# A change to a kernel

A Trainium2 kernel in Tile for eight cores. Each change is traced through the code before it is run; then its result is given, and at the end why.

## The inputs

From the reference program:

~~~python
kernel_name = 'mk_macaron_d1_jaxref_r8_39ad1c'
~~~

The reference program's inputs, by name, type and shape, before any split over the cores:

~~~text
L0_attn_x: bfloat16 [2, 1024, 128]
L0_attn_Wq: bfloat16 [128, 128]
L0_attn_Wk: bfloat16 [128, 128]
L0_attn_Wv: bfloat16 [128, 128]
L0_attn_Wb: bfloat16 [128, 4]
L0_attn_qc_w: bfloat16 [128, 4]
L0_attn_kc_w: bfloat16 [128, 4]
L0_attn_vc_w: bfloat16 [128, 4]
L0_attn_fir_s: bfloat16 [4, 32, 3]
L0_attn_fir_l: bfloat16 [4, 32, 31]
L0_attn_gW1: bfloat16 [640, 64]
L0_attn_gb1: bfloat16 [64]
L0_attn_gW2: bfloat16 [64, 4]
L0_attn_gb2: bfloat16 [4]
L0_attn_temp: bfloat16 [4]
L0_attn_eps_floor: bfloat16 [4, 4]
L0_attn_onorm_w: bfloat16 [32]
L0_attn_Wo: bfloat16 [128, 128]
L0_ffn_gate_w: bfloat16 [128, 8]
L0_ffn_gate_b: bfloat16 [8]
L0_ffn_w1: bfloat16 [8, 128, 512]
L0_ffn_b1: bfloat16 [8, 512]
L0_ffn_w2: bfloat16 [8, 512, 128]
L0_ffn_b2: bfloat16 [8, 128]
~~~

## The kernel

This version passes the check below. Parts that the changes do not touch are left out, as marked.

~~~python
import contextlib
import ml_dtypes
import numpy as np
import concourse.bass as bass
from concourse.libnrt import CoreAddress, get_dma_mask_from_physical, logical_to_physical_core_id
from concourse import mybir
from concourse.kernels.custom_comms.mesh import tile_mesh_allgather_device
A = mybir.ActivationFunctionType
O = mybir.AluOpType
X = mybir.AxisListType.X
f32 = mybir.dt.float32
bf = mybir.dt.bfloat16
GROUPS = [list(range(8))]
HALO = 33
NT = 256 + HALO
ND = 1
NM = 8 - ND
PDT = f32
def input_shard_spec():
    return {}
def _consts():
    i = np.arange(128)
    ident = np.eye(128)
    jj = i[:, None] % 32
    cc = np.arange(32)[None, :]
    c64 = np.arange(64)[None, :]
    blk = (i[:, None] % 64) // 32 == c64 // 32
# ... lines 28 to 33 left out
    for k in range(384):
        br, kind = k // 96, (k % 96) // 32
        if kind == 0:
            mean[k, br] = 1.0 / 32
        else:
            ind[k, br, kind - 1, :] = 1.0
    ind = ind.reshape(3, 128, 32).transpose(1, 0, 2).reshape(128, 96)
# ... lines 41 to 47 left out
    for e in range(8):
        ee[e, e, :] = 1.0
    p0 = 1.0 * (jj == cc)
    cb = np.concatenate([ident, mmask, amask, p0, headm, ind, mean, sm], 1)
    ce = np.concatenate([ee[:8].reshape(8, 1024), np.tile(np.arange(8)[:, None] / 16.0, (1, 128))], 1)
    cr = np.concatenate([i[:64, None] == i[None, :] % 32, i[:64, None] == i[None, :] % 64], 1)
    cf = np.concatenate([ident, np.tile(np.arange(8)[None] / 16.0, (128, 1))], 1)
# ... lines 55 to 61 left out
def kernel(tc, ins, outs):
# ... lines 63 to 65 left out
    V, S, G, PE, SP = nc.vector, nc.scalar, nc.gpsimd, nc.tensor, nc.sync
# ... lines 67 to 73 left out
    with st:
# ... lines 75 to 77 left out
        def T(shape, dt, name):
            return sb.tile(shape, dt, name=name)
        def PS(name, dt=f32, tag="b", bufs=None):
            bufs = bufs or (3 if tag in "bh" else 2)
            return ps.tile([128, 512 if dt == f32 else 1024], dt, name=name, tag=tag, bufs=bufs)
        def after(i):
            return tc.issue_after(i.ins)
        NCB = cb_np.shape[1]
        NCF = cf_np.shape[1]
# ... lines 87 to 100 left out
        def ldw1(eng, e0, e1):
            eng.dma_start(out=w1[:, e0:e1, :], in_=W1[e0:e1].rearrange("e d h -> d e h"))
        def ldw2(eng, e0, e1):
            eng.dma_start(out=w2[:, e0:e1].rearrange("p e c d -> p e (c d)"), in_=W2[e0:e1].rearrange("e (p c) d -> p e (c d)", c=4))
        pid = SP.partition_id()
        vpid = V.partition_id()
        S.dma_start(out=cf[:], in_=cfd[:, :])
        S.dma_start(out=gwb[:], in_=ins["L0_ffn_gate_w"][:, :])
        S.dma_start(out=b1z[:8, :], in_=ins["L0_ffn_b1"][:, :])
        ldw1(S, 0, 2)
        S.dma_start(out=gbb[:], in_=ins["L0_ffn_gate_b"][:].unsqueeze(0))
        xin = T([128, 3, 128], bf, "xin")
        V.memset(xin[:, 2, :], 0.0)
        SP.dma_start(out=xin[:, 0:2, :], in_=x[bass.ds(pid * 256, 256), :].rearrange("(p n) d -> p n d", p=128))
        SP.dma_start(out=xin[:HALO, 2, :], in_=x[bass.ds(((pid + 7) % 8) * 256 + 223, HALO), :])
        cw = T([128, 3, 4], bf, "cw")
        wqkv = T([128, 3, 128], bf, "wqkv")
        for k, n in enumerate("qkv"):
            SP.dma_start(out=cw[:, k, :], in_=ins["L0_attn_" + n + "c_w"][:, :])
        ldw1(SP, 2, 4)
        for k, n in enumerate("qkv"):
            SP.dma_start(out=wqkv[:, k, :], in_=ins["L0_attn_W" + n][:, :])
        ee = T([128, 9, 128], bf, "ee")
        G.memset(ee[:], 0.0)
        SP.dma_start(out=ee[:8].rearrange("p a b -> p (a b)"), in_=ced[:, :])
        SP.dma_start(out=b2[:8, :], in_=ins["L0_ffn_b2"][:, :])
        ldw1(SP, 4, 8)
        ldw2(SP, 0, 4)
        ldw2(SP, 4, 8)
        cr = T([64, 256], bf, "cr")
        SP.dma_start(out=cb[:], in_=cbd[:, :])
        core = T([128, 8], f32, "core")
        SP.dma_start(out=core[:], in_=cored[bass.ds(pid, 1), :, :].rearrange("o p k -> p (o k)"))
        off = [0]
        def cut(n, rows=128):
            ap = cb[:rows, off[0] : off[0] + n]
            off[0] += n
            return ap
# ... lines 139 to 154 left out
        wb = T([128, 4], bf, "wb")
        SP.dma_start(out=fw[:, 0:3], in_=ins["L0_attn_fir_s"][:, :, :].rearrange("h d k -> (h d) k"))
        SP.dma_start(out=fw[:, 3:34], in_=ins["L0_attn_fir_l"][:, :, :].rearrange("h d k -> (h d) k"))
        gw1x = T([128, 64], bf, "gw1x")
        gw1s = T([128, 3, 64], bf, "gw1s")
        gw1b = T([32, 4, 64], bf, "gw1b")
        gW1 = ins["L0_attn_gW1"]
        SP.dma_start(out=gw1s[:], in_=gW1[128:512, :].rearrange("(n p) k -> p n k", p=128))
        SP.dma_start(out=gw1b[:], in_=gW1[512:640, :].rearrange("(r d) k -> d r k", d=32))
        SP.dma_start(out=gw2s[:], in_=ins["L0_attn_gW2"][:, :])
        SP.dma_start(out=cr[:], in_=crd[:, :])
        SP.dma_start(out=rowb[:, 0:64], in_=ins["L0_attn_gb1"][:].unsqueeze(0))
        SP.dma_start(out=rowb[:, 64:68], in_=ins["L0_attn_gb2"][:].unsqueeze(0))
        SP.dma_start(out=rowb[:, 68:72], in_=ins["L0_attn_temp"][:].unsqueeze(0))
        SP.dma_start(out=rowb[:, 72:88], in_=ins["L0_attn_eps_floor"][:, :].rearrange("h r -> (h r)").unsqueeze(0))
        SP.dma_start(out=rowb[:, 88:120], in_=ins["L0_attn_onorm_w"][:].unsqueeze(0))
        SP.dma_start(out=gw1x[:], in_=gW1[0:128, :])
        SP.dma_start(out=wb[:], in_=ins["L0_attn_Wb"][:, :])
        wo = T([128, 128], bf, "wo")
        SP.dma_start(out=wo[:], in_=ins["L0_attn_Wo"][:, :])
        eps5 = T([128, 1], f32, "eps5")
        V.memset(eps5[:], 1e-5)
# ... lines 177 to 190 left out
        def dum(n, N=512, tag="b"):
            pwm = PS("pwm", tag=tag)
            for _ in range(n):
                i = PE.matmul(pwm[:, 0:N], lhsT=hot[:, 0:128], rhs=hot[:, 0:N], start=True, stop=True)
            return i
# ... lines 196 to 233 left out
        def ffn(nm, xt, nt, acc, fin=None, mid=None):
            C_ = [0, 128, 256][:nt]
            N = 256 + (HALO if nt == 3 else 0)
            M = 128 * nt
            f1 = nt == 3
            B8 = [128, nt, 8]
            ptr = PS(nm + "ptr", bf if f1 else f32, tag="g")
            xf = T([128, M], f32, nm + "xf")
            pl = PS(nm + "pl", tag="g")
# ... lines 243 to 246 left out
            def tr(t):
                PE.transpose(ptr[:, C_[t] : C_[t] + 128], xt[:, t, :], identb[:] if f1 else identf)
            def gate(t):
                PE.matmul(pl[:, 8 * t : 8 * t + 8], lhsT=xf[:, C_[t] : C_[t] + 128], rhs=gw[:], start=True, stop=True)
            def norm(t):
                V.tensor_scalar(xq[:, t, :], xt[:, t, :], mv[:, t, 0:1], rs[:, t : t + 1], op0=O.subtract, op1=O.mult)
                P = min(128, N - C_[t])
                PE.transpose(ptq[:, C_[t] : C_[t] + P], xq[:P, t, :], identb[:P, :P])
            def logit(t):
                V.scalar_tensor_tensor(lg[:, t, :], pl[:, 8 * t : 8 * t + 8], rs[:, t : t + 1], gb[:], op0=O.mult, op1=O.add)
# ... lines 257 to 259 left out
            if f1:
# ... lines 261 to 298 left out
                dum(3)
            else:
                mv, rs = layernorm(nm, [(xt[:, t, :], 128) for t in range(nt)], nt)
                with after(lnp[-1]):
# ... lines 303 to 327 left out
            for c in range(4):
                if c == 3:
                    if f1:
                        dum(2, tag="h")
                        folds1(0)
                        folds1(1)
                    else:
                        dum(3, 256, tag="h")
                    for t in range(nt):
# ... lines 337 to 350 left out
            def mask(e):
                V.scalar_tensor_tensor(xm[:, e, :], pmk[:, :N], (ND + e) / 16.0, xb[:], op0=O.is_equal, op1=O.mult)
            for e in range(2):
                mask(e)
            for c in range(4):
                p1m.append(PS(nm + "p1m", tag="b" if c < 3 else "h"))
                PE.matmul(p1m[c][:, :N], lhsT=b1c[:, c, :], rhs=selT[:, :N], start=True, stop=False)
            den = T(B8, f32, nm + "den")
# ... lines 359 to 399 left out
            def accum(p2s, ts, e0, e1):
                for e in range(e0, e1):
                    for p2, t in zip(p2s, ts):
                        ap = p2[:, 128 * (e - e0) : 128 * (e - e0) + 128]
                        if t == 1 and e in ((1, 2, 3) if f1 else (1, 2, 3, 4)):
                            yh = sb.tile([128, 128], f32, name=nm + "yh", tag="yh", bufs=4)
# ... lines 406 to 408 left out
                            side.append(yh)
                        else:
                            dst = fin if fin is not None and e == 7 else acc
                            V.scalar_tensor_tensor(dst[:, t, :], ap, wg[:, t, e : e + 1], acc[:, t, :], op0=O.mult, op1=O.add)
            pb2 = PS(nm + "pb2", tag="g")
            p2 = PS(nm + "p2", tag="h")
# ... lines 415 to 421 left out
            for k, (a, b) in enumerate(((1, 3), (3, 5), (5, 7), (7, 8))):
                tags = (["h", "g"], ["b"] * 2, ["h"] * 2, ["b"] * 2)[k]
                q = [PS(nm + "p2", tag=tags[t]) for t in range(2)]
                tt = (1, 0) if k == 2 and not f1 else (0, 1)
                for c, t in [(c, t) for c in range(4) for t in range(2)] if k == 0 else [(c, t) for t in tt for c in range(4)]:
                    PE.matmul(q[t][:, 0 : 128 * (b - a)], lhsT=h[:, c, C_[t] : C_[t] + 128], rhs=w2[:, a:b, c, :], start=c == 0, stop=c == 3)
                if k == 2 and f1:
# ... lines 429 to 472 left out
        def folds0():
            for k in range(3):
                G.tensor_tensor(dg[:, 4 * k : 4 * k + 4], identb[:].unsqueeze(1).broadcast_to([128, 4, 128]), cw[:, k, :].unsqueeze(2).broadcast_to([128, 4, 128]), op=O.mult)
        cwx = T([128, 3, 512], bf, "cwx")
        def folds1(k):
            pk = PS("pfold", tag="h")
            PE.matmul(pk[:], lhsT=ones, rhs=dg[:, 4 * k : 4 * k + 4, :].rearrange("p a b -> p (a b)"), start=True, stop=True)
            S.activation(cwx[:, k, :], pk[:], A.Copy)
            G.tensor_tensor(wf[:, :, k, :], cwx[:, k, :].rearrange("p (a b) -> p a b", a=4), wqkv[:, k, :].unsqueeze(1).broadcast_to([128, 4, 128]), op=O.mult)
        def foldfd(a, b):
            G.tensor_tensor(fd[:, a:b], identb[:].unsqueeze(1).broadcast_to([128, b - a, 128]), fw[:, a:b].unsqueeze(2).broadcast_to([128, b - a, 128]), op=O.mult)
        wse = T([32, 64], bf, "wse")
        wde = T([4, 2, 64], bf, "wde")
        def folds2r():
            G.tensor_copy(rowd[:, 0, :].rearrange("p (a b) -> p a b", a=2), rowb[:, 0:64].unsqueeze(1).broadcast_to([1, 2, 64]))
            G.tensor_copy(rowd[:, 1, :].rearrange("p (a b) -> p a b", a=4), rowb[:, 88:120].unsqueeze(1).broadcast_to([1, 4, 32]))
            G.tensor_copy(gw1d[:], gw1x[:].unsqueeze(1).broadcast_to([128, 2, 64]))
# ... lines 490 to 508 left out
        def folds2a():
            pst, pso = pss_
            S.activation(wse[:], pst[:32, 256:320], A.Copy)
            S.activation(wde[:].rearrange("p a b -> p (a b)"), pst[:4, 320:448], A.Copy)
            S.activation(wbm[:], pst[:, 0:256].rearrange("p (a b) -> p a b", a=4), A.Copy)
            S.activation(sm4[:, 0:30], pso[:, 0:30], A.Copy)
        def folds2e():
            V.tensor_scalar(rt[:], sm4[:, 4:8], 0.2, 10.0, op0=O.max, op1=O.min)
            V.reciprocal(rt[:], rt[:])
            G.tensor_tensor(wbd[:, 3], wbm[:, 3:4, :].broadcast_to([128, 4, 64]), headm.unsqueeze(2).broadcast_to([128, 4, 64]), op=O.mult)
# ... lines 519 to 533 left out
        def mid0():
            folds0()
        def mid2():
            folds2r()
            foldfd(8, 17)
            foldfd(17, 26)
            foldfd(26, 34)
        def mid1():
            foldfd(0, 8)
        with tc.manual_schedule(engines={mybir.EngineType.PE, mybir.EngineType.Pool, mybir.EngineType.DVE}):
# ... lines 544 to 550 left out
            xnb = T([128, 3, 128], bf, "xnb")
            pa = PS("pa", bf)
            pah = PS("pah", bf)
            xT = T([128, NT], bf, "xT")
            for t in range(2):
                V.tensor_scalar(xnb[:, t, :], x1[:, t, :], mv[:, t, 0:1], rs[:, t : t + 1], op0=O.subtract, op1=O.mult)
                PE.transpose(pa[:, 128 * t : 128 * t + 128], xnb[:, t, :], ident)
            V.tensor_scalar(xnb[:HALO, 2, :], xh, mv[:HALO, 2, 0:1], rs[:HALO, 2:3], op0=O.subtract, op1=O.mult)
            PE.transpose(pah[:, 0:HALO], xnb[:HALO, 2, :], ident[:HALO, :HALO])
            dum(1)
            V.tensor_copy(xT[:, HALO:].rearrange("c (p n) -> c n p", n=2), pa[:, 0:256].rearrange("c (n p) -> c n p", n=2))
            V.tensor_scalar(xT[:, 0:HALO], pah[:, 0:HALO], core[:, 0:1], None, op0=O.mult)
            folds2e()
        def hold(ap):
            pwm = PS("pwm")
            n = ap.shape[-1]
            PE.matmul(pwm[:, 0:n], lhsT=identf, rhs=ap, start=True, stop=True)
        def zero(p, n):
            PE.matmul(p[:, 0:n], lhsT=warm[:, 0:128], rhs=warm[:, 0:n], start=True, stop=False, skip_group_check=True)
        def hb(ap):
            return ap.unsqueeze(2).broadcast_to([128, 4, 32])
        def hv(ap):
            return ap.rearrange("p (h d) -> p h d", h=4)
        def hv2(ap):
            return ap.rearrange("p t (h d) -> p t h d", h=4)
        def hb2(ap):
            return ap.unsqueeze(3).broadcast_to([128, 2, 4, 32])
        H4 = [slice(32 * h, 32 * h + 32) for h in range(4)]
        DG = [(r, (r + k) % 4) for k in range(4) for r in range(4)]
        with tc.manual_schedule(engines={mybir.EngineType.PE, mybir.EngineType.DVE, mybir.EngineType.Activation, mybir.EngineType.Pool}):
            NV = NT - 3
# ... lines 582 to 612 left out
            def fir(n):
                for j in range(taps[0], min(34, taps[0] + n)):
                    if j < 3:
                        PE.matmul(pf[:, 0:256], lhsT=fd[:, j, :], rhs=vT[:, 28 + j : 284 + j], start=j == 0, stop=j == 2)
                    else:
                        PE.matmul(pf[:, 256:512], lhsT=fd[:, j, :], rhs=vT[:, j - 3 : j + 253], start=j == 3, stop=j == 33)
                taps[0] = min(34, taps[0] + n)
# ... lines 620 to 646 left out
            for q, src in enumerate((kn, kb)):
# ... lines 648 to 650 left out
                if not q:
                    S.activation(kkT[:, q].rearrange("p b c -> p (b c)"), pk[:, 0:256], A.Copy)
                else:
                    V.tensor_copy(kkT[:, q].rearrange("p b c -> p (b c)"), pk[:, 0:256])
            fir(3)
            def xpand(E, dst, src):
                E.tensor_tensor(dst, src.unsqueeze(2).broadcast_to([128, 4, 4, 32]), headm.unsqueeze(1).unsqueeze(3).broadcast_to([128, 4, 4, 32]), op=O.mult)
            stt = T([128, 2, 4, 2, 4], f32, "stt")
            G.memset(stt[:], 1.0)
# ... lines 660 to 666 left out
            for h in range(4):
# ... lines 668 to 678 left out
                if h == 0:
                    zc = T([128, 2, 2, 64], bf, "zc")
                    S.activation(zc[:], pgv, A.Copy)
                    G.tensor_tensor(z0[:, :, :, h, :], zc[:], mm, op=O.mult)
                else:
                    V.tensor_tensor(z0[:, :, :, h, :], pgv, mm, op=O.mult)
            for t in range(2):
# ... lines 686 to 696 left out
            def gatmm(h):
                pgat[h] = PS("pgat", tag="b" if h else "h")
                for t in range(2):
                    PE.matmul(pgat[h][:, 128 * t : 128 * t + 128], lhsT=kkT[H4[h], 0, t, :], rhs=qT[H4[h], t, :], start=True, stop=True, tile_position=(32 * h, 0))
            def gat(h):
                pav = pgat[h][:, 0:256].rearrange("p (t d) -> p t d", t=2)
                V.tensor_tensor(amx[:, :, h, :], pav, amask.unsqueeze(1).broadcast_to([128, 2, 128]), op=O.mult)
# ... lines 704 to 708 left out
            for k in range(5):
                if k < 4:
                    for t in range(2):
# ... lines 712 to 714 left out
                        pmv = pm[:, 0:512].rearrange("p (a h d) -> p a h d", a=2, h=4)
                        for a in range(2 if k < 3 else 1):
                            for h in range(4):
                                for r in range(2):
# ... lines 719 to 721 left out
                        elif t == 0:
                            V.tensor_copy(zn[:], pmv)
                        else:
                            S.activation(zn[:], pmv, A.Copy)
                for t in range(2):
# ... lines 727 to 730 left out
                    if t == 0 and k == 4:
                        V.tensor_copy(yb[t][k + 1][:], pyv[t])
                    else:
                        S.activation(yb[t][k + 1][:], pyv[t], A.Copy)
                if k < 4:
# ... lines 736 to 748 left out
            for t in range(2):
# ... lines 750 to 752 left out
                if t == 0:
                    V.tensor_scalar(an[t][:].rearrange("p a b -> p (a b)"), pA[:, 0:128], -1.0, None, op0=O.mult)
                else:
                    al = S.activation(an[t][:].rearrange("p a b -> p (a b)"), pA[:, 0:128], A.Copy, scale=-1.0)
            pw_ = PS("pw_")
# ... lines 758 to 784 left out
            def red(t, k):
                src = (bsq, br)[k][:, t, 0:2, :].rearrange("p r (h d) -> p r h d", h=4)
                V.tensor_reduce(stt[:, t, 0:2, k, :], src, axis=X, op=(O.add, O.max)[k])
# ... lines 788 to 791 left out
                PE.matmul(pSv[:, t, 0:32], lhsT=ident, rhs=p0, start=False, stop=False, skip_group_check=True)
            for r in range(4):
                for t in range(2):
                    for h in range(4):
                        PE.matmul(pSv[H4[h], t, 32:64], lhsT=knx[:, t, h, r, :], rhs=uw[t][:, h, 0, :], start=False, stop=False, skip_group_check=True)
                for t in range(2):
                    for h in range(4):
                        if r == 0:
                            PE.matmul(pSv[H4[h], t, 0:32], lhsT=an[t][H4[h], r, :], rhs=p0[H4[h], :], start=False, stop=False, tile_position=(32 * h, 32 * h), skip_group_check=True)
                        else:
                            PE.matmul(pSv[H4[h], t, :], lhsT=an[t][H4[h], r, :], rhs=sk[r][H4[h], t, :], start=False, stop=r == 3, tile_position=(32 * h, 32 * h), skip_group_check=True)
                V.tensor_copy(sk[r + 1][:], pSv)
                n = 2 if r < 3 else 1
                G.tensor_tensor(sbd[r + 1][:, 0:n], sk[r + 1][:, 0:n, 32:64].unsqueeze(2).broadcast_to([128, n, 4, 32]), headm.unsqueeze(1).unsqueeze(3).broadcast_to([128, n, 4, 32]), op=O.mult)
                fill(r)
                if r == 0:
                    for t in range(2):
                        for k in range(2):
                            PE.transpose(pbr[:, 256 * t + 128 * k : 256 * t + 128 * k + 128], brT[:, k, 128 * t : 128 * t + 128], ident)
                    S.activation(br[:, :, 0:2, :], pbr[:, 0:512].rearrange("p (t k c) -> p t k c", t=2, k=2), A.Copy)
                    S.activation(bsq[:, :, 0:2, :], br[:, :, 0:2, :], A.Square)
                if r == 1:
                    V.tensor_tensor(qh[:].rearrange("p a b -> p (a b)"), qT[:].rearrange("p a b -> p (a b)"), pw_[:, 0:256], op=O.subtract)
                if r == 2:
                    red(0, 1)
            s4 = sk[4]
            p1T = T([128, 32], bf, "p1T")
            V.transpose(p1T[:], s4[:, 1, 0:32])
            pmsg = PS("pmsg")
            zero(pmsg, 64)
            PE.matmul(pmsg[:, 32:64], lhsT=ident, rhs=s4[:, 1, 32:64], start=False, stop=False, skip_group_check=True)
            for h in range(4):
                PE.matmul(pmsg[H4[h], 0:32], lhsT=s4[H4[h], 0, 0:32], rhs=p1T[H4[h], :], start=False, stop=True, tile_position=(32 * h, 32 * h), skip_group_check=True)
                PE.matmul(pmsg[H4[h], 32:64], lhsT=p1T[H4[h], :], rhs=s4[H4[h], 0, 32:64], start=False, stop=True, tile_position=(32 * h, 32 * h), skip_group_check=True)
            mine = T([128, 64], bf, "mine")
            V.tensor_copy(mine[:], pmsg[:, 0:64])
            red(1, 1)
            red(0, 0)
            red(1, 0)
            V.tensor_scalar(stt[:, :, :, 0, :], stt[:, :, :, 0, :], 1.0 / 32, 1e-8, op0=O.mult, op1=O.max)
            tile_mesh_allgather_device(tc, ev[:, 3:11, :], mine[:], "R P F -> S P R F", replica_groups=GROUPS)
            prt = PS("prt")
            prv = prt[:, 0:256].rearrange("p (t c) -> p t c", t=2)
            for t in (1, 0):
                PE.matmul(prv[:, t, 0:32], lhsT=ident, rhs=qh[:, t, 0:32], start=True, stop=True)
            for t in (1, 0):
                for r in range(1, 4):
                    for h in range(4):
                        PE.matmul(prv[H4[h], t, H4[r]], lhsT=sk[r][H4[h], t, 0:32], rhs=qh[H4[h], t, H4[r]], start=True, stop=True, tile_position=(32 * h, 32 * h))
            rT = T([128, 2, 128], bf, "rT")
            r1b = T([128, 128], bf, "r1b")
            S.activation(r1b[:], prv[:, 1, :], A.Copy)
            S.activation(rT[:, 0, :], prv[:, 0, :], A.Copy)
            for t in range(2):
                for r in range(1, 4):
                    PE.matmul(ptk[H4[r], t, :], lhsT=qh[:, t, H4[r]], rhs=sbd[r][:, t].rearrange("p a b -> p (a b)"), start=False, stop=False, skip_group_check=True)
            for t in range(2):
                for r in range(1, 4):
                    PE.matmul(pot_[:, t, H4[r]], lhsT=sbd[r][:, t].rearrange("p a b -> p (a b)"), rhs=qh[:, t, H4[r]], start=False, stop=False, skip_group_check=True)
            s4q = sbd[4][:, 0].rearrange("p a b -> p (a b)")
            PE.matmul(pot_[:, 1, :], lhsT=s4q, rhs=r1b[:], start=False, stop=False, skip_group_check=True)
            PE.matmul(ptk[:, 1, :], lhsT=r1b[:], rhs=s4q, start=False, stop=False, skip_group_check=True)
            pr1 = PS("pr1")
            for h in range(4):
                PE.matmul(pr1[H4[h], 0:128], lhsT=s4[H4[h], 0, 0:32], rhs=r1b[H4[h], :], start=True, stop=True, tile_position=(32 * h, 32 * h))
            S.activation(rT[:, 1, :], pr1[:, 0:128], A.Copy)
            S.activation(stt[:, :, :, 0, :], stt[:, :, :, 0, :], A.Sqrt)
            for r, hf in ((0, 0), (0, 1), (1, 0)):
                PE.matmul(pg_[hf], lhsT=wbd[:, r, 2 * hf : 2 * hf + 2, :].rearrange("p a b -> p (a b)"), rhs=brT[:, r, :], start=False, stop=False, skip_group_check=True)
            pss = PS("pss")
            for t in range(2):
                PE.transpose(pss[:32, 128 * t : 128 * t + 128], stt[:, t].rearrange("p a b c -> p (a b c)"), identf)
            PE.matmul(pg_[1], lhsT=wbd[:, 1, 2:4, :].rearrange("p a b -> p (a b)"), rhs=brT[:, 1, :], start=False, stop=False, skip_group_check=True)
            stT = T([32, 256], bf, "stT")
            S.activation(stT[:], pss[:32, 0:256], A.Copy)
            def wstm(hf):
                PE.matmul(pg_[hf], lhsT=wst[:, 2 * hf : 2 * hf + 2, :].rearrange("p a b -> p (a b)"), rhs=stT[:], start=False, stop=False, skip_group_check=True)
            em = T([128, 3, 64], bf, "em")
            V.tensor_tensor(em[:], ev[:, bass.ds(vpid, 3), :], core[:, 1:4].unsqueeze(2).broadcast_to([128, 3, 64]), op=O.mult)
            sj = em[:, 0, 32:64]
            for j in range(2):
                px = PS("px")
                PE.matmul(px[:, 0:32], lhsT=ident, rhs=em[:, j + 1, 32:64], start=True, stop=False, skip_group_check=True)
                for h in range(4):
                    PE.matmul(px[H4[h], 0:32], lhsT=em[H4[h], j + 1, 0:32], rhs=sj[H4[h]], start=False, stop=True, tile_position=(32 * h, 32 * h), skip_group_check=True)
                if j == 0:
                    sn = T([128, 32], bf, "sin0")
                    V.tensor_copy(sn[:], px[:, 0:32])
                    sj = sn[:]
                wstm(j)
            sbd_in = T([128, 4, 32], bf, "sbd_in")
            V.tensor_tensor(sbd_in[:], px[:, 0:32].unsqueeze(1).broadcast_to([128, 4, 32]), headm.unsqueeze(2).broadcast_to([128, 4, 32]), op=O.mult)
            sinb = sbd_in[:].rearrange("p a b -> p (a b)")
            PE.matmul(po[:, 0:256], lhsT=sinb, rhs=rT[:].rearrange("p a b -> p (a b)"), start=False, stop=True, skip_group_check=True)
            for t in range(2):
                PE.matmul(ptk[:, t, :], lhsT=rT[:, t, :], rhs=sinb, start=False, stop=True, skip_group_check=True)
            sqT = T([128, 256], bf, "sqT")
            i = S.activation(sqT[:], po[:, 0:256], A.Square)
            S.activation(brT[:, 2, :], po[:, 0:256], A.Copy)
            mxd = T([128, 2, 4], f32, "mxd")
            V.tensor_reduce(mxd[:], hv2(ptk), axis=X, op=O.max)
            psd = PS("psd")
            PE.matmul(psd[:4, 0:256], lhsT=headm, rhs=sqT[:], start=True, stop=True)
            sdr = T([4, 256], f32, "sdr")
            i = S.activation(sdr[:], psd[:4, 0:256], A.Sqrt, scale=1.0 / 32)
            S.preload_act_table(A.Gelu)
            pmx = PS("pmx")
            for t in range(2):
                PE.transpose(pmx[:4, 128 * t : 128 * t + 128], mxd[:, t, :], identf)
            V.tensor_scalar(sdm[:4, :], sdr[:], 1e-4, None, op0=O.max)
            V.tensor_copy(sdm[32:36, :], pmx[:4, 0:256])
            for hf in range(2):
                PE.matmul(pg_[hf], lhsT=wbd[:, 2, 2 * hf : 2 * hf + 2, :].rearrange("p a b -> p (a b)"), rhs=brT[:, 2, :], start=False, stop=False, skip_group_check=True)
            for hf in range(2):
                PE.matmul(pg_[hf], lhsT=wsd[:, 2 * hf : 2 * hf + 2, :].rearrange("p a b -> p (a b)"), rhs=sdm[:], start=False, stop=True, skip_group_check=True)
            hm = T([128, 2, 256], bf, "hm")
            for hf in range(2):
                S.activation(hm[:, hf, :], pg_[hf], A.Gelu, bias=gb1)
            S.activation(br[:, :, 2, :], ptk, A.Copy)
            plg = PS("plg")
            PE.matmul(plg[:, 0:32], lhsT=onesf[:], rhs=b2t[0:1].rearrange("p a b -> p (a b)").unsqueeze(1).broadcast_to([1, 2, 16]), start=True, stop=False, skip_group_check=True)
            for t in range(2):
                for hf in range(2):
                    PE.matmul(plg[:, 16 * t + 8 * hf : 16 * t + 8 * hf + 8], lhsT=hm[:, hf, 128 * t : 128 * t + 128], rhs=gw2bd[:, hf].rearrange("p a b -> p (a b)"), start=False, stop=True, skip_group_check=True)
            dum(6)
            l = T([128, 8, 4], f32, "l")
            lp = plg[:, 0:32].rearrange("p (h r) -> p h r", r=4)
            mx = T([128, 8], f32, "mx")
            def b4(ap):
                return ap.unsqueeze(2).broadcast_to([128, 8, 4])
            V.tensor_reduce(mx[:], lp, axis=X, op=O.max)
            V.tensor_tensor(l[:], lp, b4(mx[:]), op=O.subtract)
            th = T([128, 8, 4], f32, "th")
            i = S.activation(th[:], l[:], A.Tanh, scale=0.5)
            S.preload_act_table(A.Sqrt)
            den = T([128, 8, 4], f32, "den")
            V.tensor_scalar(den[:], th[:], -1.0, 1.0, op0=O.mult, op1=O.add)
            V.reciprocal(den[:], den[:])
            ex = T([128, 8, 4], f32, "ex")
            V.scalar_tensor_tensor(ex[:], th[:], 1.0, den[:], op0=O.add, op1=O.mult)
            sx = T([128, 8], f32, "sx")
            V.tensor_reduce(sx[:], ex[:], axis=X, op=O.add)
            hold(sx[:])
            dum(4)
            fs = T([128, 8, 4], f32, "fs")
            V.tensor_tensor(fs[:].rearrange("p (t h) r -> p t h r", t=2), flr[:].rearrange("p (a b) -> p a b", a=4).unsqueeze(1).broadcast_to([128, 2, 4, 4]), sx[:].rearrange("p (t h) -> p t h", t=2).unsqueeze(3).broadcast_to([128, 2, 4, 4]), op=O.mult)
            V.tensor_tensor(ex[:], ex[:], fs[:], op=O.max)
            ws = T([128, 8], f32, "ws")
            we = T([128, 8], f32, "we")
            om = T([128, 2, 4, 128], f32, "om")
            oo = T([128, 2, 128], f32, "oo")
            ot = T([128, 2, 2, 128], f32, "ot")
            o2 = T([128, 2, 128], f32, "o2")
            os_ = T([128, 2, 4], f32, "os")
            onn = T([128, 2, 128], bf, "onn")
            pot = PS("pot", bf)
            oT = T([128, 256], bf, "oT")
            pat = PS("pat")
            x2 = T([128, 2, 128], f32, "x2")
            def wmul(E, t, r0, r1):
                n = r1 - r0
                wv = ex[:, 4 * t : 4 * t + 4, r0:r1].rearrange("p h r -> p r h").unsqueeze(3).broadcast_to([128, n, 4, 32])
                E.tensor_tensor(om[:, t, r0:r1, :].rearrange("p r (h d) -> p r h d", h=4), br[:, t, r0:r1, :].rearrange("p r (h d) -> p r h d", h=4), wv, op=O.mult)
            wmul(G, 1, 0, 2)
            wmul(V, 0, 0, 4)
            wmul(V, 1, 2, 4)
            V.tensor_tensor(ot[:, 0], om[:, 0, 0:2, :], om[:, 0, 2:4, :], op=O.add)
            G.tensor_tensor(ot[:, 1, 0, :], om[:, 1, 0, :], om[:, 1, 1, :], op=O.add)
            V.tensor_tensor(ot[:, 1, 1, :], om[:, 1, 2, :], om[:, 1, 3, :], op=O.add)
            V.tensor_tensor(oo[:, 0, :], ot[:, 0, 0, :], ot[:, 0, 1, :], op=O.add)
            V.tensor_tensor(oo[:, 1, :], ot[:, 1, 0, :], ot[:, 1, 1, :], op=O.add)
            V.tensor_reduce(ws[:], ex[:], axis=X, op=O.add)
            V.scalar_tensor_tensor(we[:], ws[:], 1e-5, ws[:], op0=O.mult, op1=O.mult)
            hold(oo[:, 0, 0:8])
            dum(4)
            for t in range(2):
                S.activation(o2[:, t, :], oo[:, t, :], A.Square)
                V.tensor_reduce(os_[:, t, :], hv(o2[:, t, :]), axis=X, op=O.add)
            V.scalar_tensor_tensor(os_[:].rearrange("p a b -> p (a b)"), os_[:].rearrange("p a b -> p (a b)"), 1.0 / 32, we[:], op0=O.mult, op1=O.add)
            S.activation(os_[:], os_[:], A.Sqrt)
            hold(os_[:].rearrange("p a b -> p (a b)"))
            dum(2, 256)
            osr = T([128, 2, 4], f32, "osr")
            V.reciprocal(osr[:], os_[:])
            for t in range(2):
                V.tensor_tensor(hv(onn[:, t, :]), hv(oo[:, t, :]), hb(osr[:, t, :]), op=O.mult)
                PE.transpose(pot[:, 128 * t : 128 * t + 128], onn[:, t, :], ident)
            dum(2, 256)
            V.tensor_copy(oT[:], pot[:, 0:256])
            for n in range(2):
                PE.matmul(pat[:, 128 * n : 128 * n + 128], lhsT=oT[:].rearrange("c (p n) -> c n p", n=2)[:, n, :], rhs=wop[:], start=True, stop=True)
            dum(3, 256)
            for n in range(2):
                V.tensor_tensor(x2[:, n, :], pat[:, 128 * n : 128 * n + 128], x1[:, n, :], op=O.add)
        x3 = T([128, 2, 128], f32, "x3")
        fin = T([128, 2, 128], bf, "fin")
        with tc.manual_schedule(engines={mybir.EngineType.PE, mybir.EngineType.DVE}):
            ffn("f2", x2, 2, x3, fin)
        fing = T([128, 8, 256], bf, "fing")
        G.memset(fing[:], 0.0)
        fsrc = fin[:].rearrange("p a b -> p (a b)")
        with tc.collective(replica_groups=GROUPS, shared_outs=[fing[:]], sems=1) as cc:
            (recv,) = cc.sems
            for arm in tc.SwitchCoreId([mybir.EngineType.Pool], n=128):
                rank = arm.logical % 8
                base = arm.logical - rank
                dst = logical_to_physical_core_id(base)
                to = CoreAddress.from_physical(dst)
                cc.remote_dma(fing[:, rank, :], fsrc, remote_sem=recv, pid=to.pnc, routing_id=to.rid, dma_engine_mask=get_dma_mask_from_physical(arm.pa.phys, dst))
                if rank == 0:
                    inc = sum(get_dma_mask_from_physical(logical_to_physical_core_id(base + r), dst).bit_count() for r in range(8))
                    cc.wait_inc(recv, inc, acquire=[fing[:]])
        ov = out.rearrange("(r p n) d -> p r (n d)", r=8, p=128)
        for k in range(4):
            (SP if k % 2 else S).dma_start(out=ov[:, 2 * k : 2 * k + 2, :], in_=fing[:, 2 * k : 2 * k + 2, :])
~~~

## The check

Each version is built for the chip and then run in the instruction-level simulator with its race detector on. The run must end, and the outputs must be finite and agree with the reference within bounds. A version can fail by a data race, a semaphore race, a deadlock, NaN or inf, wrong values, a read of memory that it has not written, or a refusal by the build. The simulator fills memory that was never written with NaN and refuses most reads of bytes that still belong to an earlier tile. Tile gives a tile its slot at its first write; tiles of one tag take their slots in the order in which the code first writes them, while other ready work may be reordered; a deadlock over slots is found when the kernel is built. The race detector takes semaphore waits and drains, with what follows from them, as order. Queue order serves between TensorE's matmuls and transposes, except in the row-tile case below; on another engine it does not order a compute instruction's write after an earlier compute instruction's read, whatever the distance. It also counts as data races, when nothing orders them, two engines on one PSUM bank and 32-partition quadrant, reads included; two matmuls from different row tiles of one tiling mode into one bank and quadrant; and two Pool instructions in which different Q7 cores both read or both write the same 16 partitions, the cores being counted from each operand's start partition. A wait on an engine's compute instruction covers its earlier compute instructions. Most reads of SBUF or PSUM bytes last written under another tensor's name are refused, padding included.

## Change 1, to the kernel above

~~~diff
--- before.py
+++ after.py
@@ -989,7 +989,9 @@
             ffn("f2", x2, 2, x3, fin)
         fing = T([128, 8, 256], bf, "fing")
         G.memset(fing[:], 0.0)
+        ov = out.rearrange("(r p n) d -> p r (n d)", r=8, p=128)
         fsrc = fin[:].rearrange("p a b -> p (a b)")
+        SP.dma_start(out=ov[:, 0, :], in_=fsrc)
         with tc.collective(replica_groups=GROUPS, shared_outs=[fing[:]], sems=1) as cc:
             (recv,) = cc.sems
             for arm in tc.SwitchCoreId([mybir.EngineType.Pool], n=128):
@@ -997,10 +999,11 @@
                 base = arm.logical - rank
                 dst = logical_to_physical_core_id(base)
                 to = CoreAddress.from_physical(dst)
-                cc.remote_dma(fing[:, rank, :], fsrc, remote_sem=recv, pid=to.pnc, routing_id=to.rid, dma_engine_mask=get_dma_mask_from_physical(arm.pa.phys, dst))
-                if rank == 0:
+                if rank:
+                    cc.remote_dma(fing[:, rank, :], fsrc, remote_sem=recv, pid=to.pnc, routing_id=to.rid, dma_engine_mask=get_dma_mask_from_physical(arm.pa.phys, dst))
+                else:
                     inc = sum(get_dma_mask_from_physical(logical_to_physical_core_id(base + r), dst).bit_count() for r in range(8))
+                    cc.wait_entry_barrier(synchronizes=[fing[:]])
                     cc.wait_inc(recv, inc, acquire=[fing[:]])
-        ov = out.rearrange("(r p n) d -> p r (n d)", r=8, p=128)
-        for k in range(4):
-            (SP if k % 2 else S).dma_start(out=ov[:, 2 * k : 2 * k + 2, :], in_=fing[:, 2 * k : 2 * k + 2, :])
+        for E, a, b in ((SP, 1, 2), (S, 2, 4), (SP, 4, 6), (S, 6, 8)):
+            E.dma_start(out=ov[:, a:b, :], in_=fing[:, a:b, :])
~~~

### Trace

1. The diff, in order.
 - Hunk 1: `ov` moves up, and `SP.dma_start(out=ov[:, 0, :], in_=fsrc)` is added. It reads `fin` (SBUF, bf) and writes block 0 of `out`.
 - Hunk 2a: `cc.remote_dma(...)` moves under `if rank:`, so rank 0 no longer sends. Ranks 1 to 7 write `fing[:, rank, :]` on the base core and raise `recv`.
 - Hunk 2b: the rank 0 arm keeps the `inc` line as it was, gains `cc.wait_entry_barrier(synchronizes=[fing[:]])`, and keeps `cc.wait_inc(recv, inc, acquire=[fing[:]])`.
 - Hunk 2c: the four stores of two blocks each become stores of blocks 1, 2-3, 4-5 and 6-7, alternating SP and S.

2. The new store: are its shapes legal? `out.rearrange("(r p n) d -> p r (n d)", r=8, p=128)` with 256 rows per block gives n=2 and d=128, so `ov` is [128, 8, 256] and `ov[:, 0, :]` is [128, 256]. `fsrc` is `fin` [128, 2, 128] flattened, also [128, 256]. The earlier stores fed `out` from `fing`, a bf tile, and `fin` is bf as well, so SP performs no cast. The Trainium skill ties casts to the GpSimd queue; none arises here.

3. Is `fin` written before that store? `ffn("f2", x2, 2, x3, fin)` writes it in `accum` through `dst = fin if fin is not None and e == 7 else acc`, for t = 0 and t = 1, since the side branch covers only t == 1 with e in 1 to 4. The dependency on that tile puts a wait before the DMA. The remote send also reads `fin`, and two reads do not conflict. Part of `accum` is left out, but the e == 7 write is printed.

4. Does `out` get each block once? Block 0 comes from `fsrc`, then (1,2), (2,4), (4,6) and (6,8) cover 1 to 7. The blocks are disjoint, so no store overlaps another. On core 0, `fsrc` is its own result, which is exactly what the removed self-send put in `fing[:, 0, :]`. On ranks 1 to 7, block 0 now holds the core's own `fin` where it held the memset zeros. Their other blocks remain zero, as before, so those outputs cannot have been the full result in the passing version either. `fing[:, 0, :]` is no longer read.

5. Can a remote write arrive before `G.memset(fing[:], 0.0)` on core 0? Core 0 used to take part in the collective as a sender; now its arm has the explicit `cc.wait_entry_barrier(synchronizes=[fing[:]])`, which names the tile. The inside of that call is not printed. By its name and argument it replaces the entry wait of the removed send. It raises nothing on `recv` in the printed code: `recv` appears only in `remote_sem=recv` and in `wait_inc`.

6. Does the count on `recv` still match? The senders are run by hand with base = 0.
 - rank 0: `if rank:` is false, so there is no send and an increment of 0.
 - rank 1: sends with mask `get_dma_mask_from_physical(arm.pa.phys, dst)` and contributes that mask's bit count, b1.
 - rank 4: contributes b4 likewise.
 - rank 7: contributes b7.
 The total that arrives is b1 + ... + b7. The wait uses `for r in range(8)`, so inc = b0 + b1 + ... + b7, where b0 is the bit count of the mask from core 0 to itself.

7. Might b0 be zero? In the passing kernel, rank 0 sent to itself with that same mask, and `fing[:, 0, :]` carried block 0 of the result. The mask therefore named at least one engine. The passing wait was met by eight sends whose bit counts added up to inc, b0 among them. Hence b0 is at least 1, and the new total is short by b0. The Trainium skill states that a DMA's participating engines each post a +1 to the semaphore, which agrees with counting mask bits.

8. Does anything else raise `recv`? The local SP store in hunk 1 is an ordinary DMA whose semaphore is assigned apart from `cc.sems`. `sems=1` gives one semaphore, used only by the sends. No printed line supplies the missing b0. Core 0's Pool queue therefore stays at `cc.wait_inc` for ever; the stores of `fing` on SP and S, which depend on the acquire, never start, and the run cannot end.

9. Remaining places. The stores after the collective read `fing` blocks 1 to 7 of [128, 8, 256], within bounds. No new tile, slot or PSUM bank appears, so space and bank order are as before.

10. Weighing: the store, the blocks and the types close. The short count is certain on every schedule and is met at the rank 0 wait, before any final store of `fing`. A builder check on the count could report it earlier, but nothing printed shows one. The forecast is a hang at `cc.wait_inc`.

Verdict before the run: it deadlocks (chance of passing: 4 in 100).

### Result

The version deadlocked.

~~~text
concourse.bass_interp.DeadlockException: Deadlock detected!
 Core 0 deadlocked waiting for Sem102 (collective_1_88), sem=80 is_ge 96 in instruction I-3793
 Core 0 deadlocked waiting for Sem96 (barrier_Pool_Activation_PE_DVE_SP_gather), sem=2 is_ge 4 in instruction I-3402
~~~

## Trying a fix

Steps 6 to 8 found this fault: the rank 0 arm announces `inc` over `range(8)`, while only ranks 1 to 7 send. The message's sem=80 against 96 on collective_1_88 puts the missing b0 at 16. By the settled facts `cc.wait_inc` itself holds no queue; the dependent readers and the kernel's end wait for the count.

~~~diff
--- before.py
+++ after.py
@@ -1003,5 +1003,5 @@
                     cc.remote_dma(fing[:, rank, :], fsrc, remote_sem=recv, pid=to.pnc, routing_id=to.rid, dma_engine_mask=get_dma_mask_from_physical(arm.pa.phys, dst))
                 else:
-                    inc = sum(get_dma_mask_from_physical(logical_to_physical_core_id(base + r), dst).bit_count() for r in range(8))
+                    inc = sum(get_dma_mask_from_physical(logical_to_physical_core_id(base + r), dst).bit_count() for r in range(1, 8))
                     cc.wait_entry_barrier(synchronizes=[fing[:]])
                     cc.wait_inc(recv, inc, acquire=[fing[:]])
~~~

With `range(1, 8)` the sum counts exactly the seven senders, so inc becomes 96 - 16 = 80, the value the semaphore reached. The barrier message on Sem96 should go with it, being likely a follower. The remaining risk is `cc.wait_entry_barrier`, whose inside is not printed. The blocks of `out` add up, so passing is likely. Chance of passing: 87 in 100.

The patched version passed the check.

The pass confirms that the announced 80 matches what the seven senders deliver, and that the barrier message followed from the missing count. The patch cures the fault and gives up nothing of the change: the direct store of block 0 and the dropped self-send stay. With `cc.wait_entry_barrier` in place no race was reported; whether the call is needed was not tested. The patched version was not run on a chip.

## Why change 1 failed

The tools' rule decides the case: every announced count is waited for, by later accesses to the `acquire=` buffer and at the kernel's end, so an announced total must equal what the sends deliver. Before the change the same sum was right, because rank 0 sent to itself. A chip would hang too, since no printed line raises `recv` further; the Trainium skill's page on debugging hangs lists unsatisfiable semaphore waits among the causes.

The trace in hindsight. Steps 6 and 7 decided it: seven senders against a sum over eight, with b0 at least 1.

Step 8 is false in "Core 0's Pool queue therefore stays at `cc.wait_inc` for ever": without `block_collective=True` that call holds no engine, and the later reads of `fing` wait. Step 10 repeats it in "is met at the rank 0 wait" and in "a hang at `cc.wait_inc`". Step 8 is right that the stores of `fing` "never start".

Step 5 read `cc.wait_entry_barrier` by its name, a guess. The patched version passes with the call in place and no race reported, which agrees with that reading. Step 3 leaned on a partly omitted `accum`, though the e == 7 write is printed.

To carry over. When a change adds, drops or alters a send of a collective, recount the increments that still reach the semaphore and compare them with the announced total, including a core's send to itself.
